# A change to a kernel

A Trainium2 kernel in raw Bass. Each change is traced through the code before it is run; then its result is given, and at the end why.

## The inputs

From the reference program:

~~~python
kernel_name = 'mk_hybrid_d1_jaxref_r8_8c681b'
~~~

The reference program's inputs, by name, type and shape:

~~~text
L0_attn_a_x: float32 [16, 256, 128]
L0_attn_a_gamma: float32 [1, 1, 128]
L0_attn_a_beta: float32 [1, 1, 128]
L0_attn_a_w_qkv: float32 [128, 384]
L0_attn_a_w_out: float32 [128, 128]
L0_attn_a_b_out: float32 [128]
L0_attn_b_w_qkv: float32 [384, 128]
L0_attn_b_b_qkv: float32 [384]
L0_attn_b_w_o: float32 [128, 128]
L0_attn_b_b_o: float32 [128]
L0_attn_b_w_iq: float32 [256, 128]
L0_attn_b_b_iq: float32 [256]
L0_attn_b_w_ik: float32 [64, 128]
L0_attn_b_b_ik: float32 [64]
L0_attn_b_w_iw: float32 [4, 128]
L0_attn_b_b_iw: float32 [4]
L0_ffn_Wr: float32 [128, 8]
L0_ffn_br: float32 [8]
L0_ffn_W1: float32 [8, 128, 512]
L0_ffn_b1: float32 [8, 512]
L0_ffn_W2: float32 [8, 512, 128]
L0_ffn_b2: float32 [8, 128]
~~~

## The kernel

This version passes the check below. Parts that the changes do not touch are left out, as marked.

~~~python
from contextlib import ExitStack
import numpy as np
import concourse.bass as bass
from concourse import mybir
F32 = mybir.dt.float32
BF16 = mybir.dt.bfloat16
I32 = mybir.dt.int32
U32 = mybir.dt.uint32
ALU = mybir.AluOpType
ACT = mybir.ActivationFunctionType
AX = mybir.AxisListType
P = 128
B, S, D = 16, 256, 128
C = S // P
T = B * C
TOKENS = B * S
HEADS, DIM_HEAD = 4, 32
IDX_HEADS, IDX_DIM, TOP_K = 4, 64, 32
E, F = 8, 512
FC = F // P
NT = T + E - 1
GROUP_STEPS = {0: 1, 2: 2, 4: 3}
TURN, HEAD = 8, 8
TE_LEN = 48
EARLY = 24
EPS = 1e-5
ROW = 2 * D + 1
NEG = -3.0e38
KEEP_ROUTE, KEEP_GATHER = 32, 60
AHEAD = 8
MAGIC = 1.5 * 2.0**30
W1_AT, B1_AT, B2_AT, W2_AT = 0, F, F + FC, F + FC + D
W1_LEN, W_LEN = W2_AT, W2_AT + F
CONSTS = [("ident", P), ("blocks", P), ("ones", P), ("below", P), ("cos", S), ("sin", S), ("jth", TE_LEN),
          ("down", E), ("keep", E * T), ("step", E), ("part", 1)]
FIRST = 3 * P
CONST_AT, CONST_LEN = {}, 0
# ... lines 38 to 61 left out
    def __init__(self, base, unroll=1, turn=0):
        self.base, self.unroll, self.turn = base, unroll, turn
    def item(self, lag):
        return self.base - lag + self.unroll * self.turn
    def slot(self, lag, ring):
        return (self.base - lag) % ring
    def lap(self, lag, ring):
        return (self.base - lag) // ring + self.unroll // ring * self.turn
    def on(self, lag, items):
        return not isinstance(self.turn, int) or 0 <= self.base - lag < items
# ... lines 72 to 80 left out
def after(eng, sem, count):
    if not isinstance(count, int) or count > 0:
        eng.wait_ge(sem, count)
def alone(eng, sem, count, passed):
    if isinstance(count, int):
        after(eng, sem, count)
    else:
        eng.wait_ge(sem, count)
        eng.sem_inc(passed, 1)
def build(nc, x, w_attn, w_idx, w_experts, b1_cols, b2, w_router, cols, b_out, b_o, b_iw, b_r, consts, out):
    with ExitStack() as ctx:
        def sb(name, shape, dt=F32):
            return ctx.enter_context(nc.sbuf_tensor(name, shape, dt))
        def sem(name):
            return ctx.enter_context(nc.semaphore(name))
        def sems(name, n):
            return [sem(f"{name}{i}") for i in range(n)]
        bank = [ctx.enter_context(nc.psum_tensor(f"bank{i}", [P, 512], F32)) for i in range(8)]
        rows_dram = [nc.dram_tensor(f"rows{i}", [TOKENS, ROW], F32, kind="Internal").ap() for i in range(2)]
        x2_dram = nc.dram_tensor("x2", [TOKENS, D], F32, kind="Internal").ap()
        X = sb("X", [P, T, D])
        cst = sb("cst", [P, CONST_LEN])
        WE = sb("WE", [P, E, W_LEN])
        WA = sb("WA", [P, 4 * D])
        WR = sb("WR", [P, E])
        COL = sb("COL", [P, 10])
        WB = sb("WB", [P, 10 * D])
        WVO = sb("WVO", [P, D])
# ... lines 109 to 126 left out
        def const(name):
            a, b = CONST_AT[name]
            return cst[:, a:b]
# ... lines 130 to 141 left out
        ek = [sb(f"ek{i}", [P, C, D]) for i in range(2)]
        va = [sb(f"va{i}", [P, C, D]) for i in range(2)]
        cm = [sb(f"cm{i}", [P, D]) for i in range(2)]
        Gs = [sb(f"Gs{i}", [P, D]) for i in range(2)]
# ... lines 146 to 157 left out
        slot_tab = sb("slot_tab", [P, P, T], BF16)
        tile_tab = sb("tile_tab", [P, T, T], BF16)
        col128 = sb("col128", [P, T], BF16)
        tile_of = sb("tile_of", [P, T], BF16)
        place = sb("place", [P, T], BF16)
        oneh_slot = sb("oneh_slot", [P, P, T], BF16)
        is_tile = sb("is_tile", [P, T, T], BF16)
        oneh_tile = sb("oneh_tile", [P, 2, T, T], BF16)
        idxf = sb("idxf", [P, T])
        gidx = sb("gidx", [P, T], U32)
        pidx = sb("pidx", [P, T], U32)
        edge = sb("edge", [P, E])
        after_e = sb("after_e", [P, TE_LEN, E - 1])
        te_f = sb("te_f", [P, TE_LEN])
        ti_f = sb("ti_f", [P, TE_LEN])
        slot_f = sb("slot_f", [P, TE_LEN])
        es_f = sb("es_f", [P, TE_LEN])
        mine = sb("mine", [P, TE_LEN])
        te = sb("te", [1, TE_LEN], I32)
        ti = sb("ti", [1, TE_LEN], I32)
        G_RING = 4
        big = sb("big", [P, T * ROW])
        xg = big[:, :].rearrange("p (t w) -> p t w", t=T)
        xgT = X
        w1 = [sb(f"w1_{i}", [P, W1_LEN]) for i in range(4)]
        hT = [sb(f"hT{i}", [P, FC, P]) for i in range(2)]
        gm = [sb(f"gm{i}", [P, 1]) for i in range(2)]
        yb = [sb(f"yb{i}", [P, D]) for i in range(2)]
        stat2 = sb("stat2", [P, 2 * C, 6])
        mv2 = [sb(f"mv2_{i}", [P, 2 * C, 2]) for i in range(2)]
        vpe2 = [sb(f"vpe2_{i}", [P, 2 * C]) for i in range(2)]
        rs2 = [sb(f"rs2_{i}", [P, 2 * C]) for i in range(2)]
        nb = [sb(f"nb{i}", [P, C]) for i in range(2)]
        xb = [sb(f"xb{i}", [P, C, D]) for i in range(2)]
        xbT = [sb(f"xbT{i}", [P, S]) for i in range(2)]
        qk = [big[:, i * 4 * S:(i + 1) * 4 * S].rearrange("p (k s) -> p k s", k=4) for i in range(2)]
        qr = [sb(f"qr{i}", [P, 2, S]) for i in range(2)]
        iq = [sb(f"iq{i}", [P, 2, S]) for i in range(2)]
        ik = [sb(f"ik{i}", [P, S]) for i in range(2)]
        vb = [sb(f"vb{i}", [P, C, D]) for i in range(2)]
        iw = [sb(f"iw{i}", [P, C, IDX_HEADS]) for i in range(2)]
        rel = [big[:, (8 + 8 * i) * S:(16 + 8 * i) * S].rearrange("p (c h s) -> p c h s", c=C, h=IDX_HEADS) for i in range(2)]
        part = [big[:, (24 + 4 * i) * S:(28 + 4 * i) * S].rearrange("p (c h s) -> p c h s", c=C, h=2) for i in range(2)]
        head_sum = [sb(f"head_sum{i}", [P, C, S]) for i in range(2)]
        wk = [sb(f"wk{i}", [P, C, S]) for i in range(2)]
        m8 = sb("m8", [P, C, 8])
        pen = sb("pen", [P, C, S])
        lg = [sb(f"lg{i}", [P, C, S]) for i in range(2)]
        lmin = [sb(f"lmin{i}", [P, C]) for i in range(2)]
        pr = lg
        psm = [sb(f"psm{i}", [P, C]) for i in range(2)]
        pinv = sb("pinv", [P, C])
        prT = [sb(f"prT{i}", [P, C, S]) for i in range(2)]
        ld_c, ld_w, ld_x = sem("ld_c"), sem("ld_w"), sems("ld_x", 4)
        passed = {k: sem(f"passed_{k}") for k in ("dve", "pool", "sp")}
        ld_wb, ld_we = sem("ld_wb"), sem("ld_we")
        a_stat, a_var, a_pow, a_coef = sem("a_stat"), sem("a_var"), sem("a_pow"), sem("a_coef")
        a_xa, a_T, a_xaT, a_K, a_V = sem("a_xa"), sem("a_T"), sem("a_xaT"), sem("a_K"), sem("a_V")
        a_kneg, a_exp, a_va, a_ekT, a_ek = sem("a_kneg"), sem("a_exp"), sem("a_va"), sem("a_ekT"), sem("a_ek")
        a_ctx, a_cm, a_einv, a_G, a_Gs = sem("a_ctx"), sem("a_cm"), sem("a_einv"), sem("a_G"), sem("a_Gs")
        a_H, a_Hs, a_out, a_xres, a_pt = sem("a_H"), sem("a_Hs"), sem("a_out"), sem("a_xres"), sem("a_pt")
        c_half = sem("c_half")
        tails = []
        for n in "ab":
            tails.append({k: sem(f"{n}t_{k}") for k in
                          ("x", "st", "xf", "T", "xfT", "R", "lg") + (("mv", "ve", "rs") if n == "a" else ())} | {
                          "store": sems(f"{n}t_store", 2), "rest": sem(f"{n}t_rest")})
        rt = {k: sem(f"r_{k}") for k in ("v", "sub", "exp", "exp0", "gate", "rank", "tot", "tab", "tiles", "part", "col", "slots",
                                        "inv", "idx", "te", "mask")}
        ffns = [{k: sem(f"f{n}_{k}") for k in
                 ("T", "xgT", "w1", "H", "hA", "hV", "Y", "gm", "yb", "y")} | {
                 "g": sems(f"f{n}_g", G_RING), "s": sems(f"f{n}_s", G_RING)} for n in range(2)]
        b_ = {k: sem(f"b_{k}") for k in
              ("wvo", "row", "vo", "iwe", "st", "mv", "ve", "rs", "nb", "xb", "T", "xbT", "pj", "pje", "rp", "qr",
               "idx", "rel", "prt", "hs", "s1", "wk", "v", "pen", "S", "ttr", "exp", "PT", "prT", "PV",
               "pinv", "xo")} | {"x": sems("b_x", 2)}
        def xrows(dram, b, lo, hi):
            return dram[bass.ds(b * S, S), lo:hi].rearrange("(c p) d -> p c d", p=P)
        def tiles(b):
            return bass.ds(b * C, C)
        def loaded(engine, table, at, count, top):
            _, values = nc.values_load_multi_w_load_instructions(
                table[0:1, bass.ds(at, count)], engines=(engine,), min_val=0, max_val=top,
                skip_runtime_bounds_check_because="they were clamped when they were written")
            return values
        def incidences(eng, lag):
            yield from (Step(s) for s in range(NT + lag))
        def opens(st, lag):
            return st.base <= T and ((st.base - HEAD) % TURN == 0 or st.base == lag or st.base == T)
        block = ctx.enter_context(nc.Block())
        @block.sync
# ... lines 249 to 269 left out
            def store_rows(n, st, lag, x_of):
                t, dram = tails[n], rows_dram[n]
                b, r = st.item(lag), st.slot(lag, 2)
                sp.wait_ge(t["xf"], b + 1)
                sp.dma_start(xrows(dram, b, 0, D), xf[r][:, :, :]).then_inc(t["store"][r], 16)
                sp.wait_ge(t["x"], b + 1)
                sp.dma_start(xrows(dram, b, D, 2 * D), x_of(b, r)).then_inc(t["store"][r], 16)
            def store_gates(n):
                for k, (lo, hi) in enumerate(((0, EARLY), (EARLY, T))):
                    sp.wait_ge(rt["gate"], 2 * n + k + 1)
                    sp.dma_start(rows_dram[n][lo * P:hi * P, 2 * D:ROW].rearrange("(c p) d -> p c d", p=P),
                                 gate[:, lo:hi].unsqueeze(2), allow_slow_non_contiguous=True).then_inc(tails[n]["rest"], 16)
# ... lines 282 to 295 left out
        def _(pool):
# ... lines 297 to 302 left out
            def deviations(g, lo=0, hi=per):
                cs = slice(g * per + lo, g * per + hi)
                pool.wait_ge(a_var, g + 1)
                pool.tensor_tensor(r1[:, :, cs], v1[:, :, cs], mhalf[:, :, lo:hi], ALU.pow).then_inc(a_pow, 1)
# ... lines 307 to 314 left out
            def rstd(t, vpe, mv, rs, b, r):
                pool.wait_ge(t["mv"], b + 1)
                after(pool, t["rs"], b)
                pool.tensor_tensor(vpe[:, :], mv[r][:, :, 1], eps[:, 0:C], ALU.add).then_inc(t["ve"], 1)
                pool.wait_ge(t["ve"], b + 1)
                after(pool, t["xf"] if "xf" in t else t["xb"], b - 1)
                pool.tensor_tensor(rs[r][:, :], vpe[:, :], mhalf[:, 0, 0:C], ALU.pow).then_inc(t["rs"], 1)
            for st in steps(pool, B, 3, 7, 4, ahead=1):
                if st.base in GROUP_STEPS and st.on(-1, B):
                    deviations(GROUP_STEPS[st.base])
                if st.on(1, B):
# ... lines 326 to 332 left out
            def experts_pool(n):
# ... lines 334 to 338 left out
                for s in range(-AHEAD, NT + 2):
# ... lines 340 to 346 left out
                    j = s - E
                    if n == 1 and 0 <= j < T:
                        pool.wait_ge(f["y"], j + E)
                        pool.indirect_dma_start(out, bass.IndirectOffsetOnAxis(ap=gidx[:, j:j + 1], axis=0),
# ... lines 351 to 354 left out
            def gather_x(b):
                r = b % 2
                after(pool, b_["x"][r], 16 * C * (b // 2))
                for c in range(C):
                    t = b * C + c
                    pool.indirect_dma_start(X[:, t, :], None, x2_dram,
                                            bass.IndirectOffsetOnAxis(ap=pidx[:, t:t + 1], axis=0)
                                            ).then_inc(b_["x"][r], 16)
            def inverse_std(u):
                r = u % 2
                lo, hi = (0 if u + 2 < B else C), (2 * C if u >= 2 else C)
                pool.wait_ge(b_["mv"], u + 3)
                after(pool, b_["xb"], min(u + 1, B))
# ... lines 368 to 371 left out
            def add_heads(b, r, c):
                pool.wait_ge(b_["prt"], C * b + c + 1)
                after(pool, b_["s1"], C * (b - 1))
                pool.tensor_tensor(head_sum[r][:, c, :], part[r][:, c, 0, :], part[r][:, c, 1, :],
                                   ALU.add).then_inc(b_["hs"], 1)
# ... lines 377 to 384 left out
            for s in range(B + 2):
                b, r = s, s % 2
                if b < B:
                    pool.wait_ge(b_["pje"], 8 * b + 7)
                    pool.tensor_tensor(qk[r][:, 0:2, :], qk[r][:, 0:2, :], const("cos").unsqueeze(1).to_broadcast([P, 2, S]),
                                       ALU.mult).then_inc(b_["rp"], 1)
# ... lines 391 to 406 left out
        def _(pe):
            def router(n, b, r, where):
                t = tails[n]
                pe.wait_ge(t["xfT"], b + 1)
                after(pe, t["lg"], b)
                for c in range(C):
                    mm = pe.matmul(where[:, c * E:(c + 1) * E], xfT[r][:, c * P:(c + 1) * P], WR[:, :], start=True, stop=True)
                mm.then_inc(t["R"], 1)
            def keep_clock(count, where):
                for i in range(count):
                    pe.transpose(where, ident, ident)
            def turn_xf(n, b, r, where):
                t = tails[n]
                pe.wait_ge(t["xf"], b + 1)
                after(pe, t["xfT"], b)
                after(pe, t["lg"], b)
                for c in range(C):
                    mm = pe.transpose(where[:, c * P:(c + 1) * P], xf[r][:, c, :], ident)
                mm.then_inc(t["T"], 1)
            pe.wait_ge(ld_c, 48)
            for st in steps(pe, B, 6, 7, 4, ahead=1):
# ... lines 428 to 464 left out
                if st.on(5, B):
                    turn_xf(0, st.item(5), st.slot(5, 2), bank[6])
                if st.on(1, B):
                    p, q = st.item(1), st.slot(1, 2)
# ... lines 469 to 471 left out
                    for c in range(C):
                        mm = pe.matmul(bank[3][:, 0:D], va[q][:, c, :], ek[q][:, c, :], start=(c == 0), stop=(c == C - 1))
                    mm.then_inc(a_ctx, 1)
                if st.on(2, B):
# ... lines 476 to 482 left out
            def route_tensor(n):
                pe.wait_ge(rt["rank"], n + 1)
                pe.matmul(bank[0][:, 0:E], const("below"), incl[:, :, T - 1], start=True, stop=True)
                pe.matmul(bank[0][:, E:2 * E], ones, incl[:, :, T - 1], start=True, stop=True).then_inc(rt["tot"], 1)
                if n == 0:
                    pe.wait_ge(ld_wb, 48)
                    pe.wait_ge(b_["row"], 1)
                    pe.matmul(bank[3][:, 0:D], bv_rep[:, :], WB[:, 7 * D:8 * D], start=True, stop=True)
                    pe.matmul(bank[4][:, 0:D], WB[:, 8 * D:9 * D], WB[:, 7 * D:8 * D], start=True, stop=True).then_inc(b_["wvo"], 1)
                keep_clock(KEEP_ROUTE, bank[2][:, 0:P])
                pe.wait_ge(rt["part"], n + 1)
                pe.wait_ge(rt["col"], n + 1)
                for c in range(T):
                    if c % (T // 2) == 0:
                        pe.wait_ge(rt["slots"], 2 * n + c // (T // 2) + 1)
                    mm = pe.matmul(bank[1][:, 0:2 * T].rearrange("p (a j) -> p a j", a=2), oneh_slot[:, :, c],
                                   oneh_tile[:, :, :, c], start=(c == 0), stop=(c == T - 1))
                mm.then_inc(rt["inv"], 1)
                keep_clock(KEEP_ROUTE, bank[2][:, 0:P])
            def experts_tensor(n):
                f = ffns[n]
                pe.wait_ge(rt["te"], n + 1)
                for s in range(NT + 2):
                    st = Step(s)
                    if s % TURN == 1 and st.on(1, NT):
                        tile = loaded(mybir.EngineType.PE, ti, s - 1, TURN, T - 1)
                    if s % TURN == 2 and st.on(2, NT):
                        expert = loaded(mybir.EngineType.PE, te, s - 2, TURN, E - 1)
                    if st.on(0, T):
                        j, r = st.item(0), st.slot(0, 2)
                        g = st.slot(0, G_RING)
                        pe.wait_ge(f["g"][g], 16 * (st.lap(0, G_RING) + 1))
                        after(pe, f["xgT"], j - 1)
                        pe.transpose(bank[6 + r][:, 0:P], xg[:, j, 0:D], ident).then_inc(f["T"], 1)
                    if st.on(1, NT):
                        j, r = st.item(1), st.slot(1, 2)
                        pe.wait_ge(f["xgT"], min(j + 1, T))
                        pe.wait_ge(f["w1"], j + 1)
                        after(pe, f["hA"], 2 * (j - 1))
                        after(pe, f["hV"], 2 * (j - 1))
                        moving = xgT[:, bass.ds(tile[(s - 1) % TURN], 1), :].rearrange("p a d -> p (a d)")
                        for k in range(FC):
                            mm = pe.matmul(bank[r + 2 * (k // 2)][:, k % 2 * P:(k % 2 + 1) * P],
                                           w1[st.slot(1, 4)][:, k * P:(k + 1) * P], moving, start=True, stop=True)
                            if k % 2:
                                mm.then_inc(f["H"], 1)
                    if st.on(2, NT):
                        j, r = st.item(2), st.slot(2, 2)
                        pe.wait_ge(f["hA"], 2 * (j + 1))
                        pe.wait_ge(f["hV"], 2 * (j + 1))
                        after(pe, f["yb"], j - 1)
                        for k in range(FC):
                            mm = pe.matmul(bank[4 + r][:, 0:D], hT[r][:, k, :],
                                           WE[:, bass.ds(expert[(s - 2) % TURN], 1), W2_AT + k * D:W2_AT + (k + 1) * D
                                              ].rearrange("p a d -> p (a d)"), start=(k == 0), stop=(k == FC - 1))
                        mm.then_inc(f["Y"], 1)
# ... lines 539 to 543 left out
            def turn_rows(b, r):
                pe.wait_ge(b_["xb"], b + 1)
                for c in range(C):
                    mm = pe.transpose(bank[4][:, c * P:(c + 1) * P], xb[r][:, c, :], ident)
                mm.then_inc(b_["T"], 1)
            turn_rows(0, 0)
            for st in (Step(s) for s in range(B + 4)):
                def project(pair):
                    b, r = st.item(0), st.slot(0, 2)
                    after(pe, b_["pje"], 8 * b + 2 * (pair - 1))
                    for i in (2 * pair, 2 * pair + 1):
                        to = bank[2 + pair % 2][:, i % 2 * S:(i % 2 + 1) * S]
                        if i < 7:
                            mm = pe.matmul(to, WB[:, i * D:(i + 1) * D], xbT[r][:, :], start=True, stop=True)
                        else:
                            for c in range(C):
                                mm = pe.matmul(to[:, c * D:(c + 1) * D], xbT[r][:, c * P:(c + 1) * P], WVO[:, :],
                                               start=True, stop=True)
                    mm.then_inc(b_["pj"], 1)
                def turn_probabilities(b, r, c):
                    pe.wait_ge(b_["exp"], C * b + c + 1)
                    for k in range(C):
                        mm = pe.transpose(bank[4][:, c * S + k * P:c * S + (k + 1) * P], pr[r][:, c, k * P:(k + 1) * P], ident)
                    return mm
                def index_scores(c):
                    b, r = st.item(0), st.slot(0, 2)
                    for h in range(IDX_HEADS):
                        lo = IDX_DIM * (h % 2)
                        if h < 2:
                            after(pe, b_["rel"], 2 * (C * b + c - 1) + h + 1)
                        mm = pe.matmul(bank[h % 2][:, h // 2 * S:(h // 2 + 1) * S],
                                       iq[r][lo:lo + IDX_DIM, h // 2, c * P:(c + 1) * P], ik[r][lo:lo + IDX_DIM, :],
                                       start=True, stop=True)
                        if h >= 2:
                            mm.then_inc(b_["idx"], 1)
                if st.on(4, B):
                    after(pe, tails[1]["x"], min(st.item(3) + 1, B) if st.base >= B else st.item(3) + 1)
                    router(1, st.item(4), st.slot(4, 2), bank[7][:, S:S + C * E])
                if st.on(0, B):
                    pe.wait_ge(b_["xbT"], st.item(0) + 1)
                    project(0)
                    project(1)
                    project(2)
                if st.on(2, B):
                    b, r = st.item(2), st.slot(2, 2)
                    after(pe, b_["prT"], b)
                    turn_probabilities(b, r, 0)
                if st.on(0, B):
                    project(3)
                if st.on(2, B):
                    turn_probabilities(b, r, 1).then_inc(b_["PT"], 1)
                if st.on(0, B):
                    b, r = st.item(0), st.slot(0, 2)
                    after(pe, tails[1]["xfT"], b - 3)
                    pe.matmul(bank[5][:, S:S + C * IDX_HEADS], ones[0:1, :], rowc[:, 0:C * IDX_HEADS], start=True, stop=False)
                    for c in range(C):
                        mm = pe.matmul(bank[5][:, S + c * IDX_HEADS:S + (c + 1) * IDX_HEADS], xbT[r][:, c * P:(c + 1) * P],
                                       WB[:, 9 * D:9 * D + IDX_HEADS], start=False, stop=(c == C - 1))
                    mm.then_inc(b_["pj"], 1)
                if st.on(2, B):
                    b, r = st.item(2), st.slot(2, 2)
                    pe.wait_ge(b_["prT"], b + 1)
                    after(pe, tails[1]["x"], b)
                    after(pe, tails[1]["lg"], b - 1)
                    for c in range(C):
                        for k in range(C):
                            mm = pe.matmul(bank[7][:, c * D:(c + 1) * D], prT[r][:, c, k * P:(k + 1) * P], vb[r][:, k, :],
                                           start=(k == 0), stop=(k == C - 1))
                        mm.then_inc(b_["PV"], 1)
                if st.on(-1, B):
                    turn_rows(st.item(-1), st.slot(-1, 2))
                if st.on(0, B):
                    index_scores(0)
                if st.on(1, B):
                    b, r = st.item(1), st.slot(1, 2)
                    pe.wait_ge(b_["qr"], b + 1)
                    after(pe, b_["ttr"], C * b)
                    for c in range(C):
                        pe.matmul(bank[6][:, c * S:(c + 1) * S], qr[r][:, 0, c * P:(c + 1) * P], qr[r][:, 1, :],
                                  start=True, stop=True).then_inc(b_["S"], 1)
                if st.on(3, B):
                    pe.wait_ge(b_["iwe"], st.item(0) + 1 if st.on(0, B) else B)
                    turn_xf(1, st.item(3), st.slot(3, 2), bank[5][:, 0:S])
                if st.on(0, B):
                    index_scores(1)
            route_tensor(1)
            experts_tensor(1)
        @block.scalar
        def _(act):
            def xf_out(n, b, r, where):
                t = tails[n]
                act.wait_ge(t["T"], b + 1)
                after(act, t["R"], b - 1)
                act.activation(xfT[r][:, :], where, ACT.Copy).then_inc(t["xfT"], 1)
            def logits_out(n, b, where):
                t = tails[n]
                act.wait_ge(t["R"], b + 1)
                act.activation(logits[:, tiles(b), :], where.rearrange("p (c e) -> p c e", c=C), ACT.Copy).then_inc(t["lg"], 1)
            act.preload_act_table(ACT.Exp)
            act.wait_ge(rt["tab"], 1)
            act.activation(exp0[:, :], zero[:, :], ACT.Exp).then_inc(rt["exp0"], 1)
            act.wait_ge(ld_c, 48)
            for st in steps(act, B, 6, 7, 4, ahead=1):
                b, r = st.item(0), st.slot(0, 2)
                if st.on(0, B):
                    k = st.slot(0, 4)
                    act.wait_ge(a_T, b + 1)
                    after(act, a_out, b - 3)
                    act.activation(xaT[k][:, :], bank[2][:, 0:S], ACT.Identity, scale=COL[:, 0:1],
                                   bias=COL[:, 1:2]).then_inc(a_xaT, 1)
                if st.on(1, B):
                    p, q = st.item(1), st.slot(1, 2)
                    act.wait_ge(a_ekT, p + 1)
                    after(act, a_ctx, p - 1)
                    act.activation(ek[q][:, :, :], bank[5][:, 0:S].rearrange("p (c d) -> p c d", c=C), ACT.Copy).then_inc(a_ek, 1)
                if st.on(6, B):
                    logits_out(0, st.item(6), bank[6][:, S:S + C * E])
                if st.on(1, B):
                    p, q = st.item(1), st.slot(1, 2)
                    act.wait_ge(a_coef, 4 if st.base > 5 else p // 4 + 1)
                    after(act, tails[0]["x"], p - 1)
                    for c in range(C):
                        at = bass.ds(p * C + c, 1)
                        ins = act.activation(xres[q][:, c, :], X[:, at, :].rearrange("p a d -> p (a d)"), ACT.Identity,
                                             scale=xs[:, 0, at], bias=xs[:, 1, at])
                    ins.then_inc(a_pt, 1)
                if st.on(2, B):
                    p, q = st.item(2), st.slot(2, 2)
                    act.wait_ge(a_H, p + 1)
                    after(act, a_out, p - 1)
                    act.activation(Hs[q][:, :], bank[7][:, 0:D], ACT.Copy).then_inc(a_Hs, 1)
                if st.on(0, B):
                    act.wait_ge(a_kneg, b + 1)
# ... lines 677 to 681 left out
                    after(act, a_ctx, b - 1)
                    act.activation(va[r][:, :, :], bank[1][:, 0:S].rearrange("p (c d) -> p c d", c=C),
                                   ACT.Copy).then_inc(a_va, 1)
                if st.on(5, B):
                    xf_out(0, st.item(5), st.slot(5, 2), bank[6][:, 0:S])
            act.activation(bv_rep[:, :], ones, ACT.Copy, scale=COL[:, 9:10]).then_inc(b_["row"], 1)
            def route_exp(n, k):
                lo, hi = ((0, EARLY), (EARLY, T))[k]
                act.wait_ge(rt["sub"], 2 * n + k + 1)
                act.activation(r_b[:, lo:hi, :], r_a[:, lo:hi, :], ACT.Exp).then_inc(rt["exp"], 1)
            def route_scalar(n):
                if n == 0:
                    act.wait_ge(b_["wvo"], 1)
                    act.activation(bv_bc[:, :], bank[3][:, 0:D], ACT.Copy).then_inc(b_["row"], 1)
                    act.activation(WVO[:, :], bank[4][:, 0:D], ACT.Copy).then_inc(b_["vo"], 1)
                act.wait_ge(rt["tiles"], n + 1)
                act.activation(oneh_tile[:, 0, :, :], is_tile[:, :, :], ACT.Copy, scale=const("part")).then_inc(rt["part"], 1)
            def experts_scalar(n):
                f = ffns[n]
# ... lines 701 to 703 left out
                for st in incidences(act, 1):
                    s = st.base + (0 if isinstance(st.turn, int) else TURN * st.turn)
                    if opens(st, 0) and st.on(0, NT):
                        expert = {}
                        count = HEAD if st.base == 0 else NT - T if st.base == T else TURN
                        for k, v in enumerate(loaded(mybir.EngineType.Activation, te, s, count, E - 1)):
                            expert[st.base + k] = v
                    if st.on(0, T):
                        j, r = st.item(0), st.slot(0, 2)
                        act.wait_ge(f["T"], j + 1)
                        act.activation(xgT[:, bass.ds(j, 1), :].rearrange("p a d -> p (a d)"), bank[6 + r][:, 0:P],
                                       ACT.Copy).then_inc(f["xgT"], 1)
                    if st.on(0, NT):
                        j = st.item(0)
                        after(act, f["y"], j - 3)
                        act.activation(w1[st.slot(0, 4)][:, :], WE[:, bass.ds(expert[st.base], 1), 0:W1_LEN
                                                                  ].rearrange("p a w -> p (a w)"), ACT.Copy).then_inc(f["w1"], 1)
                    if st.on(1, NT):
                        j, r = st.item(1), st.slot(1, 2)
                        act.wait_ge(f["w1"], j + 1)
                        act.wait_ge(f["H"], 2 * j + 1)
                        after(act, f["Y"], j - 1)
                        for k in range(FC // 2):
                            act.activation(hT[r][:, k, :], bank[r][:, k * P:(k + 1) * P], ACT.Relu,
                                           bias=w1[st.slot(1, 4)][:, B1_AT + k:B1_AT + k + 1]).then_inc(f["hA"], 1)
            route_exp(0, 0)
            route_exp(0, 1)
            route_scalar(0)
            experts_scalar(0)
            act.preload_act_table(ACT.Exp)
            def normalise_b(st, lag):
                b, r = st.item(lag), st.slot(lag, 2)
                act.wait_ge(b_["nb"], b + 1)
                after(act, b_["T"], b - 1)
                for c in range(C):
                    at = bass.ds(b * C + c, 1)
                    ins = act.activation(xb[r][:, c, :], X[:, at, :].rearrange("p a d -> p (a d)"), ACT.Identity,
                                         scale=rs2[r][:, c:c + 1], bias=nb[r][:, c:c + 1])
                ins.then_inc(b_["xb"], 1)
            def turned(b, r):
                act.wait_ge(b_["T"], b + 1)
                after(act, b_["idx"], 2 * C * (b - 1))
                act.activation(xbT[r][:, :], bank[4][:, 0:S], ACT.Copy).then_inc(b_["xbT"], 1)
            normalise_b(Step(0), 0)
            turned(0, 0)
            for st in (Step(s) for s in range(B + 4)):
                b, r = st.item(0), st.slot(0, 2)
                def projected(pair, which=(0, 1)):
                    act.wait_ge(b_["pj"], 5 * b + pair + 1)
                    for i in (2 * pair + w for w in which):
                        src = bank[2 + pair % 2][:, i % 2 * S:(i % 2 + 1) * S]
                        if i == 3:
                            after(act, b_["qr"], b - 1)
                        if i < 7:
                            dst = iq[r][:, i, :] if i < 2 else ik[r][:, :] if i == 2 else qk[r][:, (0, 2, 1, 3)[i - 3], :]
                            act.activation(dst, src, ACT.Identity, bias=COL[:, 2 + i:3 + i]).then_inc(b_["pje"], 1)
                        else:
                            after(act, b_["PV"], C * (b - 1))
                            act.activation(vb[r][:, :, :], src.rearrange("p (c d) -> p c d", c=C), ACT.Copy).then_inc(b_["pje"], 1)
                if st.on(0, B):
                    projected(0)
                    projected(1)
                if st.on(2, B):
                    p, q = st.item(2), st.slot(2, 2)
                    for c in range(C):
                        act.wait_ge(b_["ttr"], C * p + c + 1)
                        after(act, b_["pinv"], p - 1)
                        act.activation(pr[q][:, c, :], lg[q][:, c, :], ACT.Exp, bias=lmin[q][:, c:c + 1], scale=-1.0,
                                       accum_out=psm[q][:, c:c + 1]).then_inc(b_["exp"], 1)
                if st.on(4, B):
                    logits_out(1, st.item(4), bank[7][:, S:S + C * E])
                if st.on(0, B):
                    projected(2)
                if st.on(2, B):
                    act.wait_ge(b_["PT"], p + 1)
                    after(act, b_["PV"], C * (p - 1))
                    act.activation(prT[q][:, :, :], bank[4][:, :].rearrange("p (c k) -> p c k", c=C), ACT.Copy).then_inc(b_["prT"], 1)
                if st.on(0, B):
                    projected(3, (0,))
                if st.on(-1, B):
                    normalise_b(st, -1)
                if st.on(0, B):
                    act.wait_ge(b_["pj"], 5 * (b + 1))
                    after(act, b_["wk"], C * (b - 1))
                    act.activation(iw[r][:, :, :],
                                   bank[5][:, S:S + C * IDX_HEADS].rearrange("p (c h) -> p c h", c=C),
                                   ACT.Copy).then_inc(b_["iwe"], 1)
                if st.on(0, B):
                    projected(3, (1,))
                for c in range(C):
                    if st.on(0, B):
                        if c == 0:
                            after(act, b_["hs"], C * (b - 1))
                            act.wait_ge(b_["iwe"], b + 1)
                        for i in range(2):
                            act.wait_ge(b_["idx"], 2 * (C * b + c) + i + 1)
                            act.activation(rel[r][:, c, i::2, :],
                                           bank[i][:, :].rearrange("p (h k) -> p h k", h=2), ACT.Relu).then_inc(b_["rel"], 1)
                    if st.on(0, B):
                        act.wait_ge(b_["rel"], 2 * (C * b + c + 1))
                        for h in range(2):
                            ins = act.activation(part[r][:, c, h, :], rel[r][:, c, h, :], ACT.Copy,
                                                 scale=iw[r][:, c, h:h + 1])
                        ins.then_inc(b_["prt"], 1)
                    if c == 0 and st.on(-1, B):
                        turned(st.item(-1), st.slot(-1, 2))
                    if c == 0 and st.on(3, B):
                        xf_out(1, st.item(3), st.slot(3, 2), bank[5][:, 0:S])
                if st.on(1, B):
                    n, m = st.item(1), st.slot(1, 2)
                    for c in range(C):
                        act.wait_ge(b_["v"], 2 * C * (TOP_K // 8 * (n + 1) - 1) + C + c + 1)
                        after(act, b_["ttr"], C * (n - 1) + c + 1)
                        act.activation(pen[:, c, :], wk[m][:, c, :], ACT.Identity, scale=-1.0,
                                       bias=far[:, :]).then_inc(b_["pen"], 1)
                if st.base == B + 1:
                    route_exp(1, 0)
            route_exp(1, 1)
            route_scalar(1)
            experts_scalar(1)
        @block.vector
        def _(dve):
            def stats(t, x_of, stat, mv, b, r, free, count):
                spread(t, x_of, stat)
                aggregate(t, stat, mv, b, r, free, count)
            def spread(t, x_of, stat):
                for c in range(C):
                    ins = dve.bn_stats(stat[:, c, :], x_of(c))
                ins.then_inc(t["st"], 1)
            def aggregate(t, stat, mv, b, r, free, count):
                alone(dve, t["st"], b + 1, passed["dve"])
                alone(dve, free, count, passed["dve"])
                for c in range(C):
                    ins = dve.bn_aggr(mv[r][:, c, :], stat[:, c, :])
                ins.then_inc(t["mv"], 1)
            def normalise(t, key, x_of, dst, mv, rs, b, r):
                dve.wait_ge(t["rs"], b + 1)
                dve.wait_ge(t["mv"], b + 1)
                for c in range(C):
                    ins = dve.tensor_scalar(dst[:, c, :], x_of(c), mv[r][:, c, 0:1], rs[r][:, c:c + 1],
                                            ALU.subtract, ALU.mult)
                ins.then_inc(t[key], 1)
            def one_tile(b, c):
                return X[:, bass.ds(b * C + c, 1), :].rearrange("p a d -> p (a d)")
            per = T // 4
            def coefficients(g):
                cs = slice(g * per, (g + 1) * per)
                dve.wait_ge(a_pow, g + 2)
                dve.tensor_scalar(xs[:, 0, cs], r1[:, 0, cs], 1.0, None, ALU.add)
                dve.scalar_tensor_tensor(xs[:, 1, cs], mv1[:, cs, 0], -1.0, r1[:, 0, cs], ALU.mult, ALU.mult).then_inc(a_coef, 1)
# ... lines 854 to 866 left out
            def twice_normal(b, r):
                after(dve, a_T, b - 1)
                for c in range(C):
                    at = bass.ds(b * C + c, 1)
                    ins = dve.tensor_scalar(xa[r][:, c, :], one_tile(b, c), mv1[:, at, 0], r1[:, 1, at],
                                            ALU.subtract, ALU.mult)
                ins.then_inc(a_xa, 1)
            links = [0]
            def link(ins):
                links[0] += 1
                ins.then_inc(rt["v"], 1)
                dve.wait_ge(rt["v"], links[0])
            v = lambda k: r_m[:, k, :]
            def route_differences(n, k):
                lo, hi = ((0, EARLY), (EARLY, T))[k]
                every = lambda a: a[:, lo:hi].unsqueeze(2).to_broadcast([P, hi - lo, E])
                dve.wait_ge(tails[n]["lg"], hi // C)
                link(dve.tensor_tensor(r_a[:, lo:hi, :], logits[:, lo:hi, :],
                                       br_bc[:, :].unsqueeze(1).to_broadcast([P, hi - lo, E]), ALU.add))
                link(dve.tensor_reduce(v(0)[:, lo:hi], r_a[:, lo:hi, :], AX.X, ALU.max))
                dve.tensor_tensor(r_a[:, lo:hi, :], r_a[:, lo:hi, :], every(v(0)), ALU.subtract).then_inc(rt["sub"], 1)
# ... lines 888 to 895 left out
            def route_gates(n, k):
                lo, hi = ((0, EARLY), (EARLY, T))[k]
                link(dve.tensor_reduce(v(2)[:, lo:hi], r_b[:, lo:hi, :], AX.X, ALU.add))
                after(dve, tails[0]["rest"], 32 * n)
                dve.reciprocal(gate[:, lo:hi], v(2)[:, lo:hi]).then_inc(rt["gate"], 1)
# ... lines 901 to 904 left out
            for st in steps(dve, B, 4, 7, 4, ahead=1):
                b, r = st.item(0), st.slot(0, 2)
                if st.base in GROUP_STEPS and st.on(-1, B):
                    variances(GROUP_STEPS[st.base])
                if st.base == 0:
                    coefficients(0)
                if st.base - 2 in GROUP_STEPS and st.on(-1, B):
                    coefficients(GROUP_STEPS[st.base - 2])
                if st.on(2, B):
# ... lines 914 to 917 left out
                if st.on(3, B):
                    n, m = st.item(3), st.slot(3, 2)
                    alone(dve, tails[0]["x"], n + 1, passed["dve"])
                    alone(dve, tails[0]["mv"], n, passed["dve"])
                    spread(tails[0], lambda c: one_tile(n, c), stat3)
                if st.on(2, B):
# ... lines 924 to 998 left out
            def experts_vector(n):
                f = ffns[n]
                dve.wait_ge(rt["mask"], 2 * n + (2 if n == 0 else 1))
                for st in incidences(dve, 2):
                    s = st.base + (0 if isinstance(st.turn, int) else TURN * st.turn)
                    if opens(st, 2) and st.on(2, NT):
                        tile = {}
                        count = HEAD - 2 if st.base == 2 else 9 if st.base == T else TURN
                        for k, val in enumerate(loaded(mybir.EngineType.DVE, ti, s - 2, count, T - 1)):
                            tile[st.base - 2 + k] = val
# ... lines 1009 to 1042 left out
            def spread_x2(st):
                b, r = st.item(-2), st.slot(-2, 2)
                alone(dve, b_["x"][r], 16 * C * (st.lap(-2, 2) + 1), passed["dve"])
                alone(dve, b_["mv"], b, passed["dve"])
                for c in range(C):
                    dve.bn_stats(stat2[:, c, :], one_tile(b, c)).then_inc(b_["st"], 1)
            def spread_x3(st):
                b = st.item(2)
                alone(dve, tails[1]["x"], b + 1, passed["dve"])
                for c in range(C):
                    dve.bn_stats(stat2[:, C + c, :], one_tile(b, c)).then_inc(tails[1]["st"], 1)
            def aggregate_both(st):
                u, r = st.item(0), st.slot(0, 2)
                after(dve, tails[1]["xf"], u - 3)
                if st.on(-2, B):
                    alone(dve, b_["st"], C * (u + 3), passed["dve"])
                if st.on(2, B):
                    alone(dve, tails[1]["st"], C * (u - 1), passed["dve"])
                for c in range(2 * C):
                    if st.on(-2, B) if c < C else st.on(2, B):
                        ins = dve.bn_aggr(mv2[r][:, c, :], stat2[:, c, :])
                ins.then_inc(b_["mv"], 1)
            def shifts(st, lag):
                b, r = st.item(lag), st.slot(lag, 2)
                dve.wait_ge(b_["rs"], b + 1)
                after(dve, b_["xb"], b - 1)
                dve.scalar_tensor_tensor(nb[r][:, :], mv2[r][:, 0:C, 0], -1.0, rs2[r][:, 0:C],
                                         ALU.mult, ALU.mult).then_inc(b_["nb"], 1)
            def attended(st):
                b, r = st.item(2), st.slot(2, 2)
                dve.wait_ge(b_["exp"], C * (b + 1))
                after(dve, tails[1]["x"], b)
                dve.reciprocal(pinv[:, :], psm[r][:, :]).then_inc(b_["pinv"], 1)
                dve.wait_ge(b_["pinv"], b + 1)
                dve.wait_ge(b_["PV"], C * (b + 1))
                dve.wait_ge(b_["xo"], b + 1)
                for c in range(C):
                    ins = dve.scalar_tensor_tensor(one_tile(b, c), bank[7][:, c * D:(c + 1) * D], pinv[:, c:c + 1],
                                                   one_tile(b, c), ALU.mult, ALU.add)
                ins.then_inc(tails[1]["x"], 1)
            def xf_b(st):
                b, r = st.item(3), st.slot(3, 2)
                after(dve, tails[1]["T"], b - 1)
                after(dve, tails[1]["store"][r], 32 * st.lap(3, 2))
                dve.wait_ge(b_["rs"], b + 5)
                u = (st.base - 1) % 2
                for c in range(C):
                    ins = dve.tensor_scalar(xf[r][:, c, :], one_tile(b, c), mv2[u][:, C + c, 0:1], rs2[u][:, C + c:C + c + 1],
                                            ALU.subtract, ALU.mult)
                ins.then_inc(tails[1]["xf"], 1)
            for u in (-2, -1):
                spread_x2(Step(u))
                aggregate_both(Step(u))
            shifts(Step(0), 0)
            for st in (Step(s) for s in range(B + 3)):
                def add_third(c):
                    dve.wait_ge(b_["hs"], C * b + c + 1)
                    dve.scalar_tensor_tensor(wk[r][:, c, :], rel[r][:, c, 2, :], iw[r][:, c, 2:3], head_sum[r][:, c, :],
                                             ALU.mult, ALU.add).then_inc(b_["s1"], 1)
                def add_fourth(c):
                    dve.wait_ge(b_["s1"], C * b + c + 1)
                    dve.scalar_tensor_tensor(wk[r][:, c, :], rel[r][:, c, 3, :], iw[r][:, c, 3:4], wk[r][:, c, :],
                                             ALU.mult, ALU.add).then_inc(b_["wk"], 1)
                def mask_logits(c):
                    alone(dve, b_["pen"], C * p + c + 1, passed["dve"])
                    alone(dve, b_["S"], C * p + c + 1, passed["dve"])
                    alone(dve, b_["PT"], p - 1, passed["dve"])
                    dve.tensor_tensor_reduce(lg[q][:, c, :], bank[6][:, c * S:(c + 1) * S], pen[:, c, :], -scale, 3.0e38,
                                             ALU.add, ALU.min, lmin[q][:, c:c + 1]).then_inc(b_["ttr"], 1)
                if st.on(1, B):
                    b, r = st.item(1), st.slot(1, 2)
                    after(dve, b_["pen"], C * (b - 1))
                    add_third(0)
                if st.on(2, B):
                    p, q = st.item(2), st.slot(2, 2)
                    mask_logits(0)
                if st.on(1, B):
                    add_third(1)
                    add_fourth(0)
                if st.on(2, B):
                    mask_logits(1)
                if st.on(1, B):
                    add_fourth(1)
                def beside(i):
                    if i == 0 and st.on(3, B):
                        xf_b(st)
                    if i == 0 and st.on(-1, B):
                        shifts(st, -1)
                    if i == 2 and st.on(2, B):
                        attended(st)
                    if i == 2 and st.on(-2, B):
                        spread_x2(st)
                    if i == 3 and st.on(2, B):
                        spread_x3(st)
                    if i == 3 and (st.on(2, B) or st.on(-2, B)):
                        aggregate_both(st)
                rounds = TOP_K // 8
                for i in range(rounds):
                    if st.on(1, B):
                        for c in range(C):
                            if i == 0:
                                alone(dve, b_["wk"], C * b + c + 1, passed["dve"])
                            else:
                                alone(dve, b_["v"], 2 * C * (rounds * b + i - 1) + C + c + 1, passed["dve"])
                            dve.max(m8[:, c, :], wk[r][:, c, :]).then_inc(b_["v"], 1)
                        for c in range(C):
                            alone(dve, b_["v"], 2 * C * (rounds * b + i) + c + 1, passed["dve"])
                            dve.match_replace(wk[r][:, c, :], m8[:, c, :], wk[r][:, c, :], NEG).then_inc(b_["v"], 1)
                    beside(i)
                if st.base == B:
                    route_differences(1, 0)
                if st.base == B + 1:
                    route_choices(1, 0)
                    route_gates(1, 0)
            route_vector(1)
            experts_vector(1)
def kernel(**inputs):
    import concourse.bacc as bacc
    from concourse.bass_utils import run_bass_kernel_spmd
    a = {k: np.asarray(v) for k, v in inputs.items()}
    def row(v):
        return np.ascontiguousarray(v).reshape(1, -1)
    w = a["L0_attn_a_w_qkv"]
    w_attn = np.concatenate([w[:, :D].T, w[:, D:2 * D], w[:, 2 * D:], a["L0_attn_a_w_out"]], axis=1)
    wt = a["L0_attn_b_w_qkv"].T
    other = np.r_[D // 2:D, 0:D // 2]
    wiq, wik = a["L0_attn_b_w_iq"].T, a["L0_attn_b_w_ik"].T
    wiw = np.zeros((D, D), np.float32)
    wiw[:, :IDX_HEADS] = a["L0_attn_b_w_iw"].T
    w_idx = np.concatenate([wiq, wik, wik, wt[:, :D], wt[:, :D][:, other], wt[:, D:2 * D], wt[:, D:2 * D][:, other],
                            a["L0_attn_b_w_o"].T, a["L0_attn_b_w_qkv"][2 * D:], wiw], axis=1)
    bq, bk, bv = np.split(a["L0_attn_b_b_qkv"], 3)
# ... lines 1175 to 1196 left out
    aps = {k: nc.dram_tensor(k, v.shape, mybir.dt.from_np(v.dtype), kind="ExternalInput").ap() for k, v in arrays.items()}
    out = nc.dram_tensor("out", (TOKENS, D), F32, kind="ExternalOutput").ap()
# ... lines 1199 to 1202 left out
~~~

## The check

Each version is built for the chip and then run in the instruction-level simulator with its race detector on. The run must end, and the outputs must be finite and agree with the reference within bounds. A version can fail by a data race, a semaphore race, a deadlock, NaN or inf, wrong values, a read of memory that it has not written, or a refusal by the build. The simulator fills memory that was never written with NaN and refuses most reads of bytes that still belong to an earlier tile.

## Change 1, to the kernel above

~~~diff
--- before.py
+++ after.py
@@ -593,6 +593,7 @@
                 if st.on(2, B):
                     turn_probabilities(b, r, 1).then_inc(b_["PT"], 1)
                 if st.on(0, B):
+                    index_scores(0)
                     b, r = st.item(0), st.slot(0, 2)
                     after(pe, tails[1]["xfT"], b - 3)
                     pe.matmul(bank[5][:, S:S + C * IDX_HEADS], ones[0:1, :], rowc[:, 0:C * IDX_HEADS], start=True, stop=False)
@@ -613,7 +614,7 @@
                 if st.on(-1, B):
                     turn_rows(st.item(-1), st.slot(-1, 2))
                 if st.on(0, B):
-                    index_scores(0)
+                    index_scores(1)
                 if st.on(1, B):
                     b, r = st.item(1), st.slot(1, 2)
                     pe.wait_ge(b_["qr"], b + 1)
@@ -624,8 +625,6 @@
                 if st.on(3, B):
                     pe.wait_ge(b_["iwe"], st.item(0) + 1 if st.on(0, B) else B)
                     turn_xf(1, st.item(3), st.slot(3, 2), bank[5][:, 0:S])
-                if st.on(0, B):
-                    index_scores(1)
             route_tensor(1)
             experts_tensor(1)
         @block.scalar
@@ -774,12 +773,12 @@
                     logits_out(1, st.item(4), bank[7][:, S:S + C * E])
                 if st.on(0, B):
                     projected(2)
+                if st.on(0, B):
+                    projected(3, (0,))
                 if st.on(2, B):
                     act.wait_ge(b_["PT"], p + 1)
                     after(act, b_["PV"], C * (p - 1))
                     act.activation(prT[q][:, :, :], bank[4][:, :].rearrange("p (c k) -> p c k", c=C), ACT.Copy).then_inc(b_["prT"], 1)
-                if st.on(0, B):
-                    projected(3, (0,))
                 if st.on(-1, B):
                     normalise_b(st, -1)
                 if st.on(0, B):
~~~

### Trace

**1. Hunks.**
- PE, first hunk: `index_scores(0)` is issued after `turn_probabilities(b, r, 1)` and before the iw matmuls. It reads `iq`, `ik`, writes `bank[0]`, `bank[1]`, waits `rel` and increments `idx`.
- PE, second: `index_scores(1)` takes the old place of `index_scores(0)`, after `turn_rows`.
- PE, third: `index_scores(1)` after `turn_xf` is gone.
- ACT: `projected(3, (0,))` (i=6, reads `bank[3]`, writes `qk[r][:, 3, :]`, increments `pje`) moves before the `prT` copy.

**2. Are `iq` and `ik` written before the earlier read?** No wait inside `index_scores` names them. `project(3)` precedes it with `after(pe, b_["pje"], 8 * b + 2 * (pair - 1))`, which is 8b+4: 4 at b=0, 60 at b=7, 124 at b=15. ACT counts i=0..3 by then, so `iq` (i=0,1) and `ik` (i=2) have landed.

**3. Can the earlier scores overwrite banks still being read?** For c=0 the waits are `rel` >= 4b-1 for bank 0 and 4b for bank 1. At b=1 these are 3 and 4, exactly the c=1 reads of item 0 by ACT. For c=1 they are 4b+1 and 4b+2, the c=0 reads. At b=0, c=0 there is no such wait, but each last expert Y group waited on `hA` and `hV` = 2(j+1), so banks 0 and 1 had been evacuated.

**4. Does anything lean on `idx` for other PE work?** `turned` for item b+1 waits `idx` >= 4b before rewriting the `xbT` slot of item b-1. The 4b-th increment comes from `index_scores(1)` of b-1, still issued after that item's projections and iw matmuls. The Trainium skill's TensorE page states that matmuls complete in program order, so the old reads are over. Rewriting `iq` at b+2 waits for `pj` 5(b+2)+1, later than both score halves of b.

**5. Is `qr` protected once S follows `index_scores(1)`?** The pool lines writing `qr` are left out. Whatever they wait on, they follow `pje` >= 8b+7 on the pool path shown, which needs `pj` 5b+4. PE issues that after S of item b-2 in iteration b-1, so the slot's old reads are finished if the write stands behind that wait.

**6. ACT move: can it stall?** i=6 needs `pj` 5b+4 from `project(3)`. PE needs before it `prT` >= p (the previous iteration), `exp` 2p+1 and `pje` 8b+4; ACT has issued these exps and copies earlier. At s=2: p=0, `pj` 14, `exp` 1, `pje` 20. None needs the current `prT` copy. `PT` follows with `exp` 2p+2, so the copy then runs. Neither `index_scores(0)` nor the iw matmuls wait on the current `prT`. At s=0,1 the `prT` block is absent and the ACT order is unchanged.

**7. Do the ACT operands still hold?** `bank[3]` is next written by `project(1)` of b+1, which waits `pje` 8(b+1). The `qk` slot was cleared for reuse by `after(act, b_["qr"], b - 1)` at i=3, earlier on the queue. The count remains i=0..5, then 7 for i=6, then 8 for i=7, so the pool wait keeps its meaning. Names `p`, `q` are still set before the copy.

**8. Does the new PE order form a cycle?** At middle trip s=7 `index_scores(1)` waits `rel` 29 and 30. ACT reaches them through `nb` 9, `pj` 40 (issued already), `wk` 12 and `hs` 12. `nb` 9 comes from DVE trip 7 at `beside(0)`, preceded by masks of p=5 needing `S` 11 and 12, from PE trip 6. `xf_b` there needs `T` 3, also PE trip 6. PV and `turn_rows` precede `index_scores(1)` on PE. ACT does `rel` c=0 before `xf_out`, so `turn_xf` being later closes no loop. S of item 6 needs `ttr` 12, from the masks of item 5. The body of `inverse_std` is partly left out; its `mv` wait, u+3 = 9 for u=6, is met by DVE trip 6.

**9. Bank 5, bank 4 and the last trips.** The iw matmuls keep `xfT` >= b-3, covering the transpose of item b-4 from the trip before; `turn_xf` keeps `iwe`. `turn_rows` still follows the `prT` b+1 wait of PV. At s=15 `idx` ends at 64 and both halves exist; for s=16..19 no scores are issued and the remaining order is unchanged.

**10. Weighing.** No missing order or cycle was found. The riskiest access is the earlier read of `iq` and `ik`, closed by the `pje` 8b+4 wait in `project(3)`; the next is the possible PE/ACT cycle, closed in steps 6 and 8. The values computed are the same. The forecast is a pass, with a small remainder for the unseen pool lines.

Verdict before the run: it passes the check (chance of passing: 93 in 100).

### Result

The version failed with a data race.

~~~text
PsumBankConflict: PSUM bank conflict (core 0): DVE READ(bank6) and the earlier PE WRITE(bank6) both use PSUM bank 6, partitions 0-31, and nothing orders them: the earlier instruction is PE instruction #824 and engine DVE is only synchronized with PE instructions through #823.
Prior Instruction I-4240 :  PE Matmult out=[dt.float32@bank6_set+256:[[512, 128], [1, 256]]] in=[dt.float32@qr0_set+256:[[512, 128], [1, 256]], dt.float32@qr0_set+128:[[512, 128], [1, 128]]] start_tensor_calc=True stop_tensor_calc=True tile_size=(128, 128) tile_position=(0, 0)  update:S[b_S]++1
Current Instruction I-12220 : DVE TENSOR_TENSOR_REDUCE_ADD_MIN wait:S[b_S]>=1 out=[dt.float32@lg0_set:[[512, 128], [1, 256]], dt.float32@lmin0_set:[[2, 128], [1, 1]]] in=[dt.float32@bank6_set:[[512, 128], [1, 256]], dt.float32@pen_set:[[512, 128], [1, 256]], 300000000000000000000000000000000000000, -0.08838834764831845] isa_opcode=174 verify=True op_name=TENSOR_TENSOR_REDUCE_ADD_MIN rd1_en=True subdim=0 shape=CustomDveShape.TTSS imm2=0.0 row=1 perf_max=0 stateful=False 
~~~

## Trying a fix

The DVE reduction reads columns 0-255 of bank 6 after `S` >= 1, while PE matmul #824 writes from column 256 in the same bank. It is S of item 0, c=1, reading `qr0`; its increment makes 2. Formerly the `pen` wait also covered it: ACT writes `pen` after reading both index halves, and `index_scores(1)` stood behind both S matmuls. The change puts it before them, so at trips 1 and 2 `pen` no longer orders the c=1 write. From trip 3, `xf_out` waits on `T`, issued behind S. The c=0 reduction must wait for both increments, C * (p + 1). The wait in `mask_logits` supplies this for items 0 and 1 and keeps the new matmul order. The printed PV and `PT` readers already await both halves.

~~~diff
--- before.py
+++ after.py
@@ -1105,5 +1105,5 @@
                 def mask_logits(c):
                     alone(dve, b_["pen"], C * p + c + 1, passed["dve"])
-                    alone(dve, b_["S"], C * p + c + 1, passed["dve"])
+                    alone(dve, b_["S"], C * (p + 1), passed["dve"])
                     alone(dve, b_["PT"], p - 1, passed["dve"])
                     dve.tensor_tensor_reduce(lg[q][:, c, :], bank[6][:, c * S:(c + 1) * S], pen[:, c, :], -scale, 3.0e38,
~~~

Both reductions now follow both bank 6 writes. PE issues the second S matmul directly behind the first, without another wait, and the next item's pair waits for both `ttr` increments, so count 2p+2 is reachable and closes no cycle. No storage changes. The banks of scores, projections and transposes keep their printed waits. The remaining risk is a second dependency on the old `idx` position in left-out pool lines. Chance of passing: 90 in 100.

The patched version passed the check.

The run confirms that waiting for `C * (p + 1)` closes the bank 6 conflict, and that no other fault stops the patched version; it was not run on a chip. The patch cures the fault. It gives up only the start of the c=0 reduction before the second S matmul is done, an overlap that the bank does not allow, and keeps every line of the change. The forecast's remaining risk concerned left-out pool lines.

## Why change 1 failed

The rule that decides the case is that two engines may not use one PSUM bank × quadrant at once, even at disjoint columns. It stands in the Trainium skill's PSUM page. Before the change the protection was indirect, through `idx`, ACT's reads and `pen`, and it rested on PE matmuls completing in order.

On a chip nothing orders the pair in the failing version. An overlap raises `PSUM_COLLISION` and can return wrong data, although the long path to `pen` probably makes it rare.

The trace in hindsight. Step 8 named "masks of p=5 needing `S` 11 and 12" but used them only to look for a cycle. Step 5 checked the S operands, and no step checked who reads `bank[6]`. Following `pen` back at trip 1, where no `turn_xf` exists, would have exposed the pair. Step 8 at s=7 was the wrong trip for this, since there `T` still covers it.

Step 8 also misplaces `T` 3: it belongs to item 2, turned in PE trip 5, not trip 6. Step 10's "No missing order" rests on the gap over `bank[6]`. Steps 2 and 6, on the earlier read of `iq` and `ik` and on the ACT move, hold, and the patched version passes with both moves in place.

To carry over. When PE work that increments a semaphore is moved ahead of other PE work, list the readers that were ordered behind the passed-over work only through that semaphore. For PSUM, check them by bank × quadrant, including the first trips, where later stages supply no waits yet.
